# A change to a kernel

A Trainium2 kernel in raw Bass. Each change is traced through the code before it is run; then its result is given, and at the end why.

## The inputs

The reference program's inputs, by name, type and shape:

~~~text
L0_attn_x: float32 [16, 256, 128]
L0_attn_w_qkv: float32 [128, 384]
L0_attn_b_qkv: float32 [384]
L0_attn_w_fc: float32 [128, 128]
L0_attn_b_fc: float32 [128]
L0_ffn_gate_w: float32 [64, 128]
L0_ffn_gate_bias: float32 [64]
L0_ffn_Wg: float32 [64, 88, 128]
L0_ffn_Wu: float32 [64, 88, 128]
L0_ffn_Wd: float32 [64, 128, 88]
L0_ffn_Sg: float32 [176, 128]
L0_ffn_Su: float32 [176, 128]
L0_ffn_Sd: float32 [128, 176]
L0_c: float32 [16, 128]
L0_wmod: float32 [128, 768]
L1_attn_Wq: float32 [128, 128]
L1_attn_Wk: float32 [128, 128]
L1_attn_Wv: float32 [128, 128]
L1_attn_Wb: float32 [128, 16]
L1_attn_Wo: float32 [128, 128]
L1_attn_bo: float32 [128]
L1_ffn_router_w: float32 [128, 9]
L1_ffn_router_b: float32 [9]
L1_ffn_w1: float32 [8, 128, 512]
L1_ffn_w2: float32 [8, 512, 128]
L1_c: float32 [16, 128]
L1_wmod: float32 [128, 768]
~~~

## The kernel

This version passes the check below. Parts that the changes do not touch are left out, as marked.

~~~python
from contextlib import ExitStack
import numpy as np
import concourse.bass as bass
from concourse import mybir
F32 = mybir.dt.float32
BF16 = mybir.dt.bfloat16
F32R = mybir.dt.float32r
ALU = mybir.AluOpType
ACT = mybir.ActivationFunctionType
AX = mybir.AxisListType
P = 128
D = 128
BATCH, SEQ = 16, 256
TOK = BATCH * SEQ
TILES = TOK // P
HEADS, DEPTH = 16, 8
LN_EPS = 1e-5
BANK = 512
def ds(start, size):
    return bass.ds(start, size)
PARTS = 3
PAIRS = PARTS * PARTS
ROWS = PAIRS * DEPTH
ROWS_M = ROWS + PARTS
HALF = HEADS // 2
# ... lines 26 to 31 stand in the diff
    ident = T["ident"]
    w_qk, w_v, w_fc, bq_col, bk_col, bv_col = (T[k] for k in ("w_qk", "w_v", "w_fc", "bq_col", "bk_col", "bv_col"))
    ca1, sa, ga, ga_bfc = mod
    rstd, nmean = T["rstd"], T["mean"]
    with ExitStack() as ctx:
        def sb(name, shape, dt=F32):
            return ctx.enter_context(nc.sbuf_tensor(name, shape, dt))
        def sem(name):
            return ctx.enter_context(nc.semaphore(name))
        xn = sb("at_xn", [P, 2, D])
        hb = sb("at_h", [P, BUFS, SEQ])
        qk = sb("at_qk", [P, 2 * SEQ])
        rest = sb("at_rest", [P, 2 * SEQ])
        rest2 = sb("at_rest2", [P, 2 * SEQ])
        part = sb("at_part", [P, PARTS, 2 * SEQ], BF16)
        qs = sb("at_qs", [P, BUFS, HEADS, SEQ], BF16)
        ks = sb("at_ks", [P, BUFS, HEADS, SEQ], BF16)
        v1 = sb("at_v", [P, BUFS, 2, HEADS, VW])
        negm = sb("at_negm", [P, BUFS, 2, HALF, 2])
        nrow = sb("at_nrow", [HALF, SEQ])
        nrest = sb("at_nrest", [HALF, SEQ])
        nrest2 = sb("at_nrest2", [HALF, SEQ])
        nzero = sb("at_nzero", [HALF, SEQ])
        npart = sb("at_npart", [HALF, PARTS, SEQ], BF16)
        pt = sb("at_p", [P, 2 * GROUP, 2, SEQ])
        osb = sb("at_o", [P, GROUPS, SEQ])
        rden = sb("at_rden", [P, 2, HEADS])
        a_tm = sb("at_a", [P, 2, HEADS, DEPTH])
        a_fm = sb("at_afm", [P, SEQ])
        upd = sb("at_upd", [P, SEQ])
        bounce = nc.dram_tensor("qk_parts", [BUFS, 2, PARTS, DEPTH, HEADS, SEQ], BF16, kind="Internal").ap()
        nbounce = nc.dram_tensor("max_parts", [BUFS, 2, PARTS, HALF, SEQ], BF16, kind="Internal").ap()
        ps = T["psum"]
        P1, P2, OB, M0, M1 = [0, 1], [2, 3], (4, 5), 6, 7
        o_ps = ps[:, 4:6, :].rearrange("p a c -> p (a c)")
        filled = sem("at_filled")
        zero_filled = sem("at_zero_filled")
        xn_ready = sem("at_xn_ready")
        xt_done = sem("at_xt_done")
        h_ready = sem("at_h_ready")
        qk_proj = sem("at_qk_proj")
        qk_ready = sem("at_qk_ready")
        part_ready = sem("at_part_ready")
        rest_ready = sem("at_rest_ready")
        part_out = sem("at_part_out")
        stacked = sem("at_stacked")
        p1_done = sem("at_p1_done")
        max_done = sem("at_max_done")
        nrow_ready = sem("at_nrow_ready")
        nsplit = sem("at_nsplit")
        nrows_out = sem("at_nrows_out")
        nrows_in = [sem(f"at_nrows_in{i}") for i in range(2)]
        vn_done = sem("at_vn_done")
        v_ready = sem("at_v_ready")
        p2_done = sem("at_p2_done")
        exp_done = sem("at_exp_done")
        pv_done = sem("at_pv_done")
        o_ready = sem("at_o_ready")
        ot_done = sem("at_ot_done")
        rden_ready = sem("at_rden_ready")
        a_ready = sem("at_a_ready")
        at_done = sem("at_at_done")
        afm_ready = sem("at_afm_ready")
        fc_done = sem("at_fc_done")
        upd_ready = sem("at_upd_ready")
        x_added = sem("at_x_added")
        block = ctx.enter_context(nc.Block())
        def live(k):
            return {
# ... lines 101 to 112 stand in the diff
        def _(pe):
            def transpose_negm(n, k, half, bank):
                pe.wait_ge(max_done, HEADS * n + HALF * (half + 1))
# ... lines 116 to 124 stand in the diff
                        if k > 0 or h >= 2:
                            pe.wait_ge(max_done, HEADS * n + h - 1)
                        for tt in range(2):
                            mm = pe.matmul(ps[:, P1[h % 2], tt * SEQ:(tt + 1) * SEQ],
                                           qs[0:ROWS, k % BUFS, h, tt * P:(tt + 1) * P], ks[0:ROWS, k % BUFS, h, :],
                                           start=True, stop=True)
                        mm.then_inc(p1_done, 1)
                    if f["p2"]:
                        m, j = n - 1, k - 1
                        if h % HALF == 0:
                            pe.wait_ge(nrows_in[h // HALF], 16 * (m + 1))
                        if j > 0 or h >= 2:
                            pe.wait_ge(exp_done, HEADS * m + h - 1)
                        for st in range(2):
                            mm = pe.matmul(ps[:, P2[h % 2], st * SEQ:(st + 1) * SEQ],
                                           ks[0:ROWS_M, j % BUFS, h, st * P:(st + 1) * P], qs[0:ROWS_M, j % BUFS, h, :],
                                           start=True, stop=True)
                        mm.then_inc(p2_done, 1)
            def pv(m, j, g):
                pe.wait_ge(exp_done, HEADS * m + GROUP * (g + 1))
                if g == 0:
                    pe.wait_ge(v_ready, m + 1)
                    if j > 0:
                        pe.wait_ge(o_ready, m)
                for st in range(2):
                    for c in range(GROUP):
                        h = GROUP * g + c
                        mm = pe.matmul(o_ps[VW * c:VW * (c + 1), g * SEQ:(g + 1) * SEQ],
                                       v1[:, j % BUFS, st, h, :], pt[:, h % (2 * GROUP), st, :],
                                       start=(st == 0), stop=(st == 1), tile_position=(0, VW * c))
                mm.then_inc(pv_done, 1)
            def iteration(n, k):
                f = live(k)
                if f["proj"]:
                    pe.wait_ge(h_ready, n + 2)
                    if live(k - 1)["p1"]:
                        pe.wait_ge(nrow_ready, 2 * n - 1)
                    for c in range(2):
# ... lines 163 to 171 stand in the diff
                            pe.wait_ge(upd_ready, n - 2)
                        for st in range(2):
                            mm = pe.matmul(ps[:, M1, st * P:(st + 1) * P], hb[:, k % BUFS, st * P:(st + 1) * P], w_v[:],
                                           start=True, stop=True)
                    if f["p2"]:
                        if not f["p1"]:
# ... lines 178 to 183 stand in the diff
                        pe.wait_ge(a_ready, n - 2)
                        pe.wait_ge(upd_ready, n - 2)
                    if f["proj"]:
                        pe.wait_ge(qk_ready, n + 2)
                    if f["p1"] or f["p2"]:
                        pe.wait_ge(v_ready, n + 1)
                        pe.wait_ge(nrow_ready, 2 * n)
                    for tt in range(2):
                        for g in range(GROUPS):
                            mm = pe.transpose(ps[:, M0 + tt, g * P:(g + 1) * P], osb[:, g, tt * P:(tt + 1) * P], ident[:])
                    mm.then_inc(ot_done, 1)
# ... lines 195 to 200 stand in the diff
                    elif f["proj"] and k >= -1:
                        pe.wait_ge(qk_ready, n + 2)
                    if f["xn"]:
                        pe.wait_ge(xn_ready, n + 3)
                        for tt in range(2):
                            mm = pe.transpose(ps[:, M0, tt * P:(tt + 1) * P], xn[:, tt, :], ident[:])
# ... lines 207 to 213 stand in the diff
                    pe.wait_ge(a_ready, n - 1)
                    for tt in range(2):
                        mm = pe.transpose(ps[:, M1, tt * P:(tt + 1) * P],
                                          a_tm[:, tt, :, :].rearrange("p h d -> p (h d)"), ident[:])
                    mm.then_inc(at_done, 1)
                scores(n, k, 3)
                if f["p2"]:
                    pv(n - 1, k - 1, 2)
                if f["tail"]:
                    pe.wait_ge(afm_ready, n - 1)
                    pe.matmul(ps[:, M1, 0:SEQ], w_fc[:], a_fm[:], start=True, stop=True).then_inc(fc_done, 1)
            run(pe, iteration)
        @block.vector
        def _(dve):
            def maxima(n, k, g):
                if not live(k)["p1"]:
                    return
                for h in range(GROUP * g, GROUP * (g + 1)):
                    dve.wait_ge(p1_done, HEADS * n + h + 1)
                    if h == 0 and k >= 2:
                        dve.wait_ge(vn_done, n)
                    nc.vector.tensor_reduce(negm[:, k % BUFS, h // HALF, h % HALF, :],
                                            ps[:, P1[h % 2], :].rearrange("p (t s) -> p t s", t=2),
                                            AX.X, ALU.max, negate=True).then_inc(max_done, 1)
            def iteration(n, k):
                f = live(k)
                if f["xn"]:
                    if k >= -1:
                        dve.wait_ge(xt_done, n + 2)
                    for tt in range(2):
                        t = 2 * n + 4 + tt
                        ins = nc.vector.tensor_scalar(xn[:, tt, :], x_tm[:, ds(t * D, D)], nmean[:, ds(t, 1)], rstd[:, ds(t, 1)],
                                                      ALU.subtract, ALU.mult)
                    ins.then_inc(xn_ready, 1)
                if f["proj"]:
                    dve.wait_ge(qk_proj, n + 2)
                    if k >= 0:
                        dve.wait_ge(part_ready, PARTS * (n + 1))
                    nc.vector.tensor_scalar(qk[:, 0:SEQ], ps[:, M0, 0:SEQ], bq_col[:, 0:1], None, ALU.add)
                    nc.vector.tensor_scalar(qk[:, SEQ:2 * SEQ], ps[:, M0, SEQ:2 * SEQ], bk_col[:, 0:1], None, ALU.add)\
                        .then_inc(qk_ready, 1)
                maxima(n, k, 0)
                if f["proj"]:
                    dve.wait_ge(part_ready, PARTS * (n + 1) + 1)
                    nc.vector.tensor_tensor(rest[:], qk[:], part[:, 0, :], ALU.subtract).then_inc(rest_ready, 1)
                maxima(n, k, 1)
                if f["proj"]:
                    dve.wait_ge(part_ready, PARTS * (n + 1) + 2)
                    nc.vector.tensor_tensor(rest2[:], rest[:], part[:, 1, :], ALU.subtract).then_inc(rest_ready, 1)
                if f["tail"]:
                    dve.wait_ge(ot_done, n - 1)
                    ov = ps[:, 6:8, :].rearrange("p t (h c) -> p (t h) c", c=VW)
                    nc.vector.reciprocal(rden[:].rearrange("p t h -> p (t h)"), ov[:, :, DEPTH]).then_inc(rden_ready, 1)
                    dve.wait_ge(rden_ready, n - 1)
                    if k >= 3:
                        dve.wait_ge(at_done, n - 2)
                    nc.vector.tensor_tensor(a_tm[:].rearrange("p t h d -> p (t h) d"), ov[:, :, 0:DEPTH],
                                            rden[:].rearrange("p t h -> p (t h)").unsqueeze(2).broadcast_to([P, 2 * HEADS, DEPTH]),
                                            ALU.mult).then_inc(a_ready, 1)
                maxima(n, k, 2)
                maxima(n, k, 3)
            nc.vector.memset(v1[:], 0.0).then_inc(filled, 1)
            nc.vector.memset(ks[64:ROWS_M, :, :, :], 1.0).then_inc(filled, 1)
            dve.wait_ge(filled, 2)
            nc.vector.memset(v1[:, :, :, :, DEPTH], 1.0).then_inc(filled, 1)
# ... lines 279 to 286 stand in the diff
                    nc.scalar.activation(pt[:, h % (2 * GROUP), :, :].rearrange("p s t -> p (s t)"), ps[:, P2[h % 2], :],
                                         ACT.Exp, scale=float(1.0 / np.sqrt(np.float32(DEPTH)))).then_inc(exp_done, 1)
            def cut(n, k, i):
                if i == 0:
                    act.wait_ge(qk_ready, n + 2)
                    if k >= 0:
                        act.wait_ge(part_out, 32 * (n + 1))
                else:
                    act.wait_ge(rest_ready, 2 * (n + 1) + i)
                nc.scalar.activation(part[:, i, :], (qk, rest, rest2)[i][:], ACT.Copy).then_inc(part_ready, 1)
            def iteration(n, k):
                f = live(k)
# ... lines 299 to 315 stand in the diff
                if f["p2"]:
                    if not f["p1"]:
# ... lines 318 to 329 stand in the diff
                        b = n + 2
                        nc.scalar.activation(hb[:, (k + 2) % BUFS, :], ps[:, M0, 0:SEQ], ACT.Identity, bias=sa[:, ds(b, 1)],
                                             scale=ca1[:, ds(b, 1)]).then_inc(h_ready, 1)
                    if f["p1"]:
                        if k > 0:
# ... lines 335 to 341 stand in the diff
                        act.wait_ge(fc_done, n - 2)
                    nc.scalar.activation(a_fm[:], ps[:, M1, 0:SEQ], ACT.Identity, bias=bv_col[:, 0:1]).then_inc(afm_ready, 1)
                if f["p2"]:
                    exps(n - 1, k - 1, 3)
                if f["tail"]:
                    b = n - 2
                    act.wait_ge(fc_done, n - 1)
                    if k >= 3:
                        act.wait_ge(x_added, n - 2)
                    nc.scalar.activation(upd[:], ps[:, M1, 0:SEQ], ACT.Identity, bias=ga_bfc[:, ds(b, 1)],
                                         scale=ga[:, ds(b, 1)]).then_inc(upd_ready, 1)
            act.wait_ge(filled, 3)
            run(act, iteration)
        @block.gpsimd
        def _(pool):
            def split_rows(n, k, half):
                c = 5 * (2 * n + half)
                pool.wait_ge(nrow_ready, 2 * n + half + 1)
                if k > 0 or half > 0:
                    pool.wait_ge(nrows_out, 16 * (2 * n + half))
                nc.gpsimd.tensor_tensor(npart[:, 0, :], nrow[:], nzero[:], ALU.add).then_inc(nsplit, 1)
                pool.wait_ge(nsplit, c + 1)
                nc.gpsimd.tensor_tensor(nrest[:], nrow[:], npart[:, 0, :], ALU.subtract).then_inc(nsplit, 1)
                pool.wait_ge(nsplit, c + 2)
                nc.gpsimd.tensor_tensor(npart[:, 1, :], nrest[:], nzero[:], ALU.add).then_inc(nsplit, 1)
                pool.wait_ge(nsplit, c + 3)
                nc.gpsimd.tensor_tensor(nrest2[:], nrest[:], npart[:, 1, :], ALU.subtract).then_inc(nsplit, 1)
                pool.wait_ge(nsplit, c + 4)
                nc.gpsimd.tensor_tensor(npart[:, 2, :], nrest2[:], nzero[:], ALU.add).then_inc(nsplit, 1)
            def iteration(n, k):
                f = live(k)
                if f["p2"]:
                    split_rows(n - 1, k - 1, 1)
                if f["p1"]:
                    split_rows(n, k, 0)
                if f["tail"]:
                    b = n - 2
                    pool.wait_ge(upd_ready, n - 1)
                    cols = x_fm[:, ds(b * SEQ, SEQ)]
                    nc.gpsimd.tensor_tensor(cols, cols, upd[:], ALU.add).then_inc(x_added, 1)
            nc.gpsimd.memset(nzero[:], 0.0).then_inc(zero_filled, 1)
            pool.wait_ge(zero_filled, 1)
            run(pool, iteration)
        @block.sync
        def _(sp):
            def held(name, x):
                if isinstance(x, int):
                    return x
# ... lines 390 to 396 stand in the diff
                        sp.dma_start(qs[r:r + DEPTH, buf, :, :], bounce[buf, 0, a]).then_inc(stacked, 16)
# ... lines 398 to 405 stand in the diff
                f = live(k)
                buf = (k + 1) % BUFS
                split1 = held(f"split1_{k}", 10 * n)
                split0 = held(f"split0_{k}", 10 * n + 5)
                cut = held(f"cut_{k}", PARTS * (n + 2))
                rows1 = held(f"rows1_{k}", 32 * n)
                rows0 = held(f"rows0_{k}", 32 * n + 16)
# ... lines 413 to 419 stand in the diff
                    for q in range(2):
                        sp.dma_start(bounce[buf, q].rearrange("a d h t -> (d h) a t"), part[:, :, q * SEQ:(q + 1) * SEQ])\
                            .then_inc(part_out, 16)
# ... lines 423 to 431 stand in the diff
MODS = 6
def setup(nc, T, A):
    with ExitStack() as ctx:
        def sb(name, shape, dt=F32):
            return ctx.enter_context(nc.sbuf_tensor(name, shape, dt))
        def sem(name):
            return ctx.enter_context(nc.semaphore(name))
        c_fm = sb("su_c", [P, 2, BATCH])
        cs = sb("su_cs", [P, 2, BATCH])
        wmod = sb("su_wmod", [P, 2, MODS * D])
        rot = sb("su_rot", [P, 2, PI_ALL, HEADS])
        w_in = sb("su_w", [P, 2 * D])
        b_in = sb("su_b", [1, 2 * D])
        b_rot = sb("su_brot", [1, 2 * D])
        t0 = sb("su_t0", [P, PI_ALL, HEADS])
        t1 = sb("su_t1", [P, PI_ALL, HEADS])
        u0 = sb("su_u0", [1, PI_ALL, HEADS])
        u1 = sb("su_u1", [1, PI_ALL, HEADS])
        one = sb("su_one", [1, 1])
        stats = sb("su_stats", [P, TILES, 6])
        var = sb("su_var", [P, TILES])
        dm = sb("su_dm", [P, TILES])
        sg = sb("su_sg", [P, 2 * 2, BATCH])
        ab = sb("su_ab", [P, 2 * 2, BATCH])
        ps = T["psum"]
        x_in = sem("su_x_in")
        c_in = sem("su_c_in")
        w_loaded = sem("su_w_loaded")
        silu_done = sem("su_silu_done")
        mod_done = sem("su_mod_done")
        bias_done = sem("su_bias_done")
        var_ready = sem("su_var_ready")
        std_ready = sem("su_std_ready")
        step = sem("su_step")
        rot_ready = sem("su_rot_ready")
        pool_done = sem("su_pool_done")
        block = ctx.enter_context(nc.Block())
        @block.sync
        def _(sp):
            sp.dma_start(T["x_tm"][:], A["x_tm"]).then_inc(x_in, 16)
            sp.dma_start(T["x_fm"][:], A["x_fm"]).then_inc(w_loaded, 16)
            sp.wait_ge(w_loaded, 16 * 10)
            sp.dma_start(T["w_gu"][:, WG:WU], A["wg"]).then_inc(T["ffn0_loaded"], 16)
            sp.dma_start(T["w_gu"][:, WU:WD], A["wu"]).then_inc(T["ffn0_loaded"], 16)
            for name in EARLY_LOADS:
                sp.dma_start(T[name][:], A[name]).then_inc(T["ffn0_loaded"], 16)
        @block.gpsimd
        def _(pool):
            pool.memset(one[:], 1.0).then_inc(pool_done, 1)
        @block.scalar
        def _(act):
            act.dma_start(c_fm[:], A["c_fm"]).then_inc(c_in, 16)
            act.dma_start(wmod[:], A["wmod"]).then_inc(c_in, 16)
            for dst, src in ((w_in[:], A["w_qk"]), (b_in[:], A["b_qk"]), (rot[:], A["rot"]), (T["w_v"][:], A["w_v"]),
                             (T["w_fc"][:], A["w_fc"]), (T["bv_col"][:], A["b_v"]), (T["bfc_col"][:], A["b_fc"]),
                             (T["ident"][:], A["ident"]), (T["bo_col"][:], A["b_o"])):
                act.dma_start(dst, src).then_inc(w_loaded, 16)
            act.wait_ge(c_in, 32)
            nc.scalar.activation(cs[:], c_fm[:], ACT.Silu).then_inc(silu_done, 1)
            act.wait_ge(var_ready, 1)
            nc.scalar.activation(dm[:], var[:], ACT.Sqrt).then_inc(std_ready, 1)
        @block.tensor
        def _(pe):
            pe.wait_ge(silu_done, 1)
            for l in range(2):
                for m in range(MODS):
                    at = (l * MODS + m) * BATCH
                    mm = pe.matmul(ps[:, 0, at:at + BATCH], wmod[:, l, m * D:(m + 1) * D], cs[:, l, :], start=True, stop=True)
            mm.then_inc(mod_done, 1)
            pe.wait_ge(rot_ready, 1)
            pe.wait_ge(pool_done, 1)
            for c in range(2):
                mm = pe.matmul(ps[:, 1, c:c + 1], b_rot[:, c * P:(c + 1) * P], one[:], start=True, stop=True)
            mm.then_inc(bias_done, 1)
        @block.vector
        def _(dve):
            n = 0
            dve.wait_ge(x_in, 16)
            for t in range(TILES):
                ins = nc.vector.bn_stats(stats[:, t, :], T["x_tm"][:, t * D:(t + 1) * D])
# ... lines 512 to 537 left out
            m = ps[:, 0, 0:2 * MODS * BATCH].rearrange("p (l k b) -> p l k b", k=3, b=BATCH)
# ... lines 539 to 560 left out
class LayerNorm:
    def __init__(self, nc, ctx, name, T, xc, hc, nt, bank, part):
        self.nc, self.T, self.xc, self.hc, self.part = nc, T, xc, hc, part
# ... lines 564 to 613 left out
    def act_h(self, act, c):
        act.wait_ge(self.n_fm, c + 1)
        for i in range(CB):
            b = CB * c + i
            ins = self.nc.scalar.activation(self.hc[:, i * SEQ:(i + 1) * SEQ], self.ps[:, i * SEQ:(i + 1) * SEQ], ACT.Identity,
                                            bias=self.T["shift"][:, self.part, ds(b, 1)],
                                            scale=self.T["scale1"][:, self.part, ds(b, 1)])
# ... lines 621 to 623 left out
class Steps:
    def __init__(self, eng, sem, base=0):
        self.eng, self.sem, self.base, self.n = eng, sem, base, 0
    def done(self, ins, wait=True):
        ins.then_inc(self.sem, 1)
        self.n += 1
        if wait:
            self.eng.wait_ge(self.sem, self.base + self.n)
# ... lines 632 to 635 left out
EHALF = EXPERTS // 2
TAKEN = -1.0e30
def route0(nc, T, A):
    x_fm, h_fm, ps = T["x_fm"], T["h_fm"], T["psum"]
    with ExitStack() as ctx:
# ... lines 641 to 671 left out
        def _(sp):
            sp.dma_start(gate_w[:], A["gate_w"]).then_inc(loaded, 16)
            sp.dma_start(gate_b[:], A["gate_b"]).then_inc(loaded, 16)
            sp.dma_start(less[:], A["less8"]).then_inc(loaded, 16)
            routed = ROUTED_TILES * D
            sp.dma_start(T["sel"][0:PARTS * EHALF], A["sel"]).then_inc(T["ffn0_loaded"], 16)
            sp.dma_start(T["w_d"][:, 0:routed], A["wd"]).then_inc(T["ffn0_loaded"], 16)
            sp.dma_start(T["w_d"][0:SHARED_ROWS, routed:HT * D], A["sd"]).then_inc(T["ffn0_loaded"], 16)
        @block.tensor
        def _(pe):
            pe.wait_ge(loaded, 48)
            def chunk(c, first):
# ... lines 684 to 687 left out
                if not first:
# ... lines 689 to 693 left out
            with pe.Fori(1, CHUNKS) as c:
# ... lines 695 to 709 left out
            with pe.Fori(1, CHUNKS // 2) as i:
# ... lines 711 to 713 left out
        def _(act):
            def chunk(c, first):
                if not first:
                    act.wait_ge(ln.x_tm, c)
                nc.scalar.activation(xc[:], cols(x_fm, c), ACT.Copy).then_inc(xc_ready, 1)
                ln.act_std(act, c)
                if not first:
# ... lines 721 to 724 left out
            with act.Fori(1, CHUNKS) as c:
# ... lines 726 to 728 left out
            def keep(c, k):
                act.wait_ge(tr_done, c + 1)
                nc.scalar.activation(T["rw"][0:PARTS * EHALF, 0, ds(c * CHUNK, CHUNK)], ps[0:PARTS * EHALF, 2 + 2 * (k % 2), :], ACT.Copy)\
                    .then_inc(tr_kept[0], 1)
            with act.Fori(0, CHUNKS // 2) as i:
# ... lines 734 to 736 left out
        def _(dve):
# ... lines 738 to 746 left out
            with dve.Fori(0, CHUNKS) as c:
# ... lines 748 to 788 left out
            part = lambda i: parts[:, :, :, i, :].rearrange("p t g e -> p (t g) e")
            half = lambda t: t[:].rearrange("p (t e) -> p t e", e=EHALF)
            s.done(v.tensor_copy(part(0), half(w1)))
            s.done(v.tensor_tensor(half(w0), half(w1), part(0), ALU.subtract))
            s.done(v.tensor_copy(part(1), half(w0)))
            s.done(v.tensor_tensor(half(w1), half(w0), part(1), ALU.subtract))
            v.tensor_copy(part(2), half(w1)).then_inc(cut, 1)
# ... lines 796 to 799 left out
            with dve.Fori(0, CHUNKS // 2) as i:
# ... lines 801 to 843 left out
def experts(nc, T, A, out):
# ... lines 845 to 847 left out
    with ExitStack() as ctx:
# ... lines 849 to 939 left out
        V_SLOT = {22: (0, 0, 0), 23: (0, 0, 1), 25: (0, 1, 0), 26: (0, 1, 1),
# ... lines 941 to 955 left out
        def run(eng, block0, block1):
            for c in range(3):
                block0(c, c)
            with eng.Fori(3, CHUNKS - 1) as c:
# ... lines 960 to 963 left out
            with eng.Fori(PEELED1, CHUNKS) as q:
# ... lines 965 to 976 left out
        def part(at):
            return weights_at(T, at, P, "_r")
        @block.sync
        def _(sp):
            sp.wait_ge(wl_done, HT * (CHUNKS - 1) + T1)
            sp.dma_start(weights_at(T, w1_low(0), T1 * P), A["w1"]).then_inc(T["ffn1_loaded"], 16)
            sp.dma_start(weights_at(T, w2_low(0), T1 * P), A["w2"]).then_inc(T["ffn1_loaded"], 16)
            for c in range(CHUNKS):
                sp.wait_ge(x_done, c + 1)
                sp.dma_start(cols(out, c), cols(x_fm, c)).then_inc(stored, 16)
            sp.wait_ge(stored, 16 * CHUNKS)
        @block.tensor
        def _(pe):
            pe.wait_ge(T["ffn0_loaded"], 16 * FFN0_LOADS)
            def three(out, w_hi, w_lo, x_hi, x_lo, first=True, last=True):
                pe.matmul(out, w_hi, x_hi, start=first, stop=False)
# ... lines 993 to 1002 left out
            def tile(c, j, k):
# ... lines 1004 to 1016 left out
                elif k > 0 and j == 1:
# ... lines 1018 to 1083 left out
            def down1(c, j, k):
# ... lines 1085 to 1093 left out
                mm = three(ps[:, ACC, :], part(w2_high(j)), part(w2_low(j)), m_hi[:, s, :], m_lo[:, s, :], j == 0, j == T1 - 1)
                if j == T1 - 1:
                    mm.then_inc(acc1_done, 1)
            def up1(c, j, k):
# ... lines 1098 to 1110 left out
                three(ps[:, HB[j % 2], :], part(w1_high(j)), part(w1_low(j)), h_hi[:], h_lo[:]).then_inc(up1_done, 1)
            def block1(c, k):
                for j in range(T1):
# ... lines 1114 to 1123 left out
                    elif j >= LAG1:
                        down1(c, j - LAG1, k)
                    elif k > 0:
# ... lines 1127 to 1134 left out
                    elif j > 0 and j % F1T == 0:
# ... lines 1136 to 1140 left out
        def _(act):
            a = nc.scalar.activation
            def h_high(n, c):
                a(h_hi[:], cols(h_fm, c), ACT.Copy).then_inc(hh_done, 1)
            def weights_high(j):
                a(w_ring[:, slot(j), 0, :, 0:rows(j)], gate_up(j), ACT.Copy).then_inc(wh_done, 1)
            def w1_highs(j):
# ... lines 1148 to 1151 left out
                a(part(w1_high(j)), weights_at(T, w1_low(j), P), ACT.Copy).then_inc(w1h_done, 1)
            def jobs(c, k, j):
                f = live(k)
                if f["a"]:
                    m = c - 1
                    if j == 3:
                        act.wait_ge(x_new, m + 1)
                        a(cols(x_fm, m), xc[:], ACT.Copy).then_inc(x_kept, 1)
# ... lines 1160 to 1165 left out
                    if 12 <= j < 12 + CT:
# ... lines 1167 to 1174 left out
                        a(vv[:, t, :], side[:, 2 * D:3 * D], ACT.Copy)
                        a(beta[:, t, :], side[:, 3 * D:QKV1], ACT.Copy).then_inc(pr_kept, 1)
# ... lines 1177 to 1179 left out
                if f["b"]:
                    m = c - 2
                    if j == 17:
                        act.wait_ge(yt_done, m + 1)
                        a(y_fm[:], side, ACT.Copy).then_inc(yfm_done, 1)
# ... lines 1185 to 1191 left out
                    if j == 23:
                        act.wait_ge(xb_done, m + 1)
                        a(cols(x_fm, m), xc[:], ACT.Copy).then_inc(xb_kept, 1)
# ... lines 1195 to 1201 left out
                    if j == 40:
                        act.wait_ge(g1t_done, m + 1)
                        a(g1[0:PARTS * E1, ds(m * CHUNK, CHUNK)], side[0:PARTS * E1, :], ACT.Copy).then_inc(g1_kept, 1)
# ... lines 1205 to 1219 left out
            def hidden_high(c, j):
                act.wait_ge(m_done, T1 * c + j + 1)
                a(m_hi[:, j % RING1, :], hm[:, j % 2, :], ACT.Copy).then_inc(mh_done, 1)
            def block1(c, k):
                for j in range(T1):
# ... lines 1225 to 1234 left out
                    if k == 0:
# ... lines 1236 to 1239 left out
                        for i in w2_tiles(j):
                            a(part(w2_high(i)), weights_at(T, w2_low(i), P), ACT.Copy).then_inc(w2h_done, 1)
                    if j > 0:
                        hidden_high(c, j - 1)
                    elif k > 0:
# ... lines 1245 to 1253 left out
        def _(dve):
# ... lines 1255 to 1263 left out
            def low_of(low, high, high_done, low_done, j):
                dve.wait_ge(high_done, j + 1)
                v.tensor_tensor(part(low(j)), weights_at(T, low(j), P), part(high(j)).bitcast(F32), ALU.subtract).then_inc(low_done, 1)
            def product_sum(out, z, half):
                at = slice(half * D // 2, (half + 1) * D // 2)
                return v.tensor_reduce(out[:, at], prod[:, z].rearrange("p h v k -> p (h v) k")[:, at], AX.X, ALU.add)
            def y_sum(m, s, z, half):
                dve.wait_ge(pool_step, pool_at(m, s, QUERY[z]))
                product_sum(y_tm[:, LT * s + z, :], z, half).then_inc(y_done, 1)
# ... lines 1273 to 1306 left out
            def jobs(c, k, j):
                f = live(k)
                if f["a"]:
# ... lines 1310 to 1334 left out
                    if j in V_SLOT:
                        s, z, half = V_SLOT[j]
                        dve.wait_ge(pool_step, pool_at(m, s, KEY[z]))
                        product_sum(vbar[:, z, :], z, half).then_inc(vbar_done, 1)
# ... lines 1339 to 1401 left out
            def block1(c, k):
                for j in range(T1):
# ... lines 1404 to 1418 left out
                    elif k > 0:
# ... lines 1420 to 1433 left out
        def _(pool):
# ... lines 1435 to 1439 left out
            heads = lambda ap: ap.rearrange("p (h v) -> p h v", v=DEPTH)
            def chunk(m, first):
# ... lines 1442 to 1450 left out
                for s in range(CB):
                    at = base + NORM + PRODUCTS * s
                    for z in range(LT):
                        if not (first and s == 0):
                            pool.wait_ge(y_done, 2 * (CT * m + LT * s - LT + z + 1))
                        tt(prod[:, z], state[:, z], tall(phi[:, 1, LT * s + z]), ALU.mult).then_inc(pool_step, 1)
                    for z in range(LT):
# ... lines 1458 to 1462 left out
                        tt(heads(uz), heads(uz), beta[:, t, :].unsqueeze(2).broadcast_to([P, HEADS, DEPTH]), ALU.mult).then_inc(u_step, 1)
                        pool.wait_ge(u_step, 2 * (CT * m + t) + 2)
                        tt(prod[:, z], wide(heads(uz)), tall(key), ALU.mult).then_inc(pool_step, 1)
# ... lines 1466 to 1471 left out
            with pool.Fori(1, CHUNKS) as m:
# ... lines 1473 to 1476 left out
def adaln_two_blocks(nc, *args):
    A, out = dict(zip(NAMES, args[:-1])), args[-1]
    with ExitStack() as ctx:
# ... lines 1480 to 1484 left out
        for name, shape in dict(x_fm=[P, TOK], h_fm=[P, TOK], ident=[P, P], bq_col=[P, 1], bk_col=[P, 1], bv_col=[P, 1],
                                bfc_col=[P, 1], bo_col=[P, 1], shift=[P, 4, BATCH], scale1=[P, 4, BATCH], gate=[P, 4, BATCH],
                                ga_bfc=[P, BATCH], ga_bo=[P, BATCH], wqkv=[P, QKV1], wo=[P, D], wr=[P, E1], b_r1=[P, E1],
# ... lines 1488 to 1492 left out
        T["psum"] = ctx.enter_context(nc.psum_tensor("psum", [P, 8, BANK], F32))
# ... lines 1494 to 1497 left out
        with ExitStack() as first:
            for name, shape in dict(mean=[P, TILES], rstd=[P, TILES], w_qk=[P, 2 * D], w_v=[P, D], w_fc=[P, D]).items():
                sb(name, shape, scope=first)
# ... lines 1501 to 1553 left out
def kernel(**inputs):
# ... lines 1555 to 1564 left out
    return np.ascontiguousarray(np.asarray(r.results[0]["out"]).T).reshape(BATCH, SEQ, D)
~~~

## The check

Each version is built for the chip and then run in the instruction-level simulator with its race detector on. The run must end, and the outputs must be finite and agree with the reference within bounds. A version can fail by a data race, a semaphore race, a deadlock, NaN or inf, wrong values, a read of memory that it has not written, or a refusal by the build. The simulator fills memory that was never written with NaN and refuses most reads of bytes that still belong to an earlier tile.

## Change 1, to the kernel above

~~~diff
--- before.py
+++ after.py
@@ -26,6 +26,7 @@
 GROUP = 4
 GROUPS = HEADS // GROUP
 BUFS = 3
+PEELED = 5
 STACK_DMAS = PARTS * PARTS + PARTS
 VW = 32
 def attention(nc, T, x_fm, x_tm, mod):
@@ -101,12 +102,15 @@
                 "xn": 0 <= k + 2 < BATCH, "proj": 0 <= k + 1 < BATCH, "p1": 0 <= k < BATCH,
                 "p2": 0 <= k - 1 < BATCH, "tail": 0 <= k - 2 < BATCH,
             }
+        def heads(g, part=None):
+            first = GROUP * g + (GROUP // 2 if part == 1 else 0)
+            return range(first, first + (GROUP if part is None else GROUP // 2))
         def run(eng, iteration):
-            for n in range(-2, 2):
+            for n in range(-2, PEELED):
                 iteration(n, n)
-            with eng.Fori(0, (BATCH - 4) // BUFS) as i:
-                for k in range(BUFS):
-                    iteration(BUFS * i + 2 + k, 2 + k)
+            with eng.Fori(0, (BATCH - 2 - PEELED) // BUFS) as i:
+                for k in range(PEELED, PEELED + BUFS):
+                    iteration(BUFS * i + k, k)
             for n in range(BATCH - 2, BATCH + 2):
                 iteration(n, n)
         @block.tensor
@@ -116,9 +120,9 @@
                 for tt in range(2):
                     mm = pe.transpose(ps[0:HALF, bank, SEQ + tt * P:SEQ + (tt + 1) * P], negm[:, k % BUFS, half, :, tt], ident[:])
                 return mm
-            def scores(n, k, g):
+            def scores(n, k, g, part=None):
                 f = live(k)
-                for h in range(GROUP * g, GROUP * (g + 1)):
+                for h in heads(g, part):
                     if f["p1"]:
                         if h == 0:
                             pe.wait_ge(stacked, 16 * STACK_DMAS * (n + 1))
@@ -163,9 +167,7 @@
                         mm = pe.matmul(ps[:, M0, c * SEQ:(c + 1) * SEQ], w_qk[:, c * P:(c + 1) * P], hb[:, (k + 1) % BUFS, :],
                                        start=True, stop=True)
                     mm.then_inc(qk_proj, 1)
-                scores(n, k, 0)
-                if f["tail"]:
-                    pv(n - 2, k - 2, GROUPS - 1)
+                scores(n, k, 0, 0)
                 if f["p1"] or f["p2"]:
                     if f["p1"]:
                         if k >= 3:
@@ -178,6 +180,9 @@
                             pe.wait_ge(upd_ready, n - 2)
                         mm = transpose_negm(n - 1, k - 1, 1, M1)
                     mm.then_inc(vn_done, 1)
+                if f["tail"]:
+                    pv(n - 2, k - 2, GROUPS - 1)
+                scores(n, k, 0, 1)
                 if f["tail"]:
                     pe.wait_ge(o_ready, n - 1)
                     if k >= 3:
@@ -195,6 +200,7 @@
                 scores(n, k, 1)
                 if f["p2"]:
                     pv(n - 1, k - 1, 0)
+                scores(n, k, 2, 0)
                 if f["p1"] or f["xn"]:
                     if f["tail"]:
                         pe.wait_ge(a_ready, n - 1)
@@ -207,7 +213,7 @@
                     if f["p1"]:
                         mm = transpose_negm(n, k, 0, M0)
                     mm.then_inc(xt_done, 1)
-                scores(n, k, 2)
+                scores(n, k, 2, 1)
                 if f["p2"]:
                     pv(n - 1, k - 1, 1)
                 if f["tail"]:
@@ -279,8 +285,8 @@
             run(dve, iteration)
         @block.scalar
         def _(act):
-            def exps(n, k, g):
-                for h in range(GROUP * g, GROUP * (g + 1)):
+            def exps(n, k, g, part=None):
+                for h in heads(g, part):
                     act.wait_ge(p2_done, HEADS * n + h + 1)
                     if h % GROUP == 0 and (k > 0 or g >= 2):
                         act.wait_ge(pv_done, GROUPS * n + g - 1)
@@ -299,17 +305,12 @@
                 if f["proj"]:
                     cut(n, k, 0)
                 if f["p2"]:
-                    exps(n - 1, k - 1, 0)
-                if f["tail"]:
-                    act.wait_ge(pv_done, GROUPS * (n - 1))
-                    if k >= 3:
-                        act.wait_ge(ot_done, n - 2)
-                    nc.scalar.activation(osb[:].rearrange("p g t -> p (g t)"), o_ps, ACT.Copy).then_inc(o_ready, 1)
+                    exps(n - 1, k - 1, 0, 0)
                 if f["p1"] or f["p2"]:
                     act.wait_ge(vn_done, n + 1)
                 if f["p1"]:
-                    if k >= 2:
-                        act.wait_ge(pv_done, GROUPS * (n - 1))
+                    if k >= 3:
+                        act.wait_ge(pv_done, GROUPS * (n - 2))
                     nc.scalar.activation(v1[:, k % BUFS, :, :, 0:DEPTH],
                                          ps[:, M1, 0:SEQ].rearrange("p (s h d) -> p s h d", s=2, d=DEPTH), ACT.Copy)\
                         .then_inc(v_ready, 1)
@@ -318,12 +319,21 @@
                         nc.scalar.sem_inc(v_ready, 1)
                     act.wait_ge(nsplit, 5 * (2 * n - 1))
                     nc.scalar.activation(nrow[:], ps[0:HALF, M1, SEQ:2 * SEQ], ACT.Copy).then_inc(nrow_ready, 1)
+                if f["tail"]:
+                    act.wait_ge(pv_done, GROUPS * (n - 1))
+                    if k >= 3:
+                        act.wait_ge(ot_done, n - 2)
+                    nc.scalar.activation(osb[:].rearrange("p g t -> p (g t)"), o_ps, ACT.Copy).then_inc(o_ready, 1)
+                if f["p2"]:
+                    exps(n - 1, k - 1, 0, 1)
                 if f["proj"]:
                     cut(n, k, 1)
                 if f["p2"]:
                     exps(n - 1, k - 1, 1)
                 if f["proj"]:
                     cut(n, k, 2)
+                if f["p2"]:
+                    exps(n - 1, k - 1, 2, 0)
                 if f["p1"] or f["xn"]:
                     act.wait_ge(xt_done, n + 3)
                     if f["xn"]:
@@ -335,7 +345,7 @@
                             act.wait_ge(nsplit, 5 * 2 * n)
                         nc.scalar.activation(nrow[:], ps[0:HALF, M0, SEQ:2 * SEQ], ACT.Copy).then_inc(nrow_ready, 1)
                 if f["p2"]:
-                    exps(n - 1, k - 1, 2)
+                    exps(n - 1, k - 1, 2, 1)
                 if f["tail"]:
                     act.wait_ge(at_done, n - 1)
                     if k >= 3:
@@ -390,7 +400,7 @@
                 r = sp.alloc_register(name)
                 sp.reg_mov(r, x)
                 return sp.snap(r)
-            def load_stacks(buf):
+            def load_stacks(buf, between):
                 for a in range(PARTS):
                     for b in range(PARTS):
                         r = DEPTH * (PARTS * a + b)
@@ -398,8 +408,11 @@
                     r = DEPTH * PARTS * a
                     sp.dma_start(ks[r:r + DEPTH * PARTS, buf, :, :],
                                  bounce[buf, 1].rearrange("b d h t -> (b d) h t")).then_inc(stacked, 16)
+                    between[a]()
+            def store_rows(buf, half, split):
+                sp.wait_ge(nsplit, split)
+                sp.dma_start(nbounce[buf, half].rearrange("i h t -> h i t"), npart[:]).then_inc(nrows_out, 16)
             def load_rows(buf, half, out):
-                sp.dma_start(nbounce[buf, half].rearrange("i h t -> h i t"), npart[:]).then_inc(nrows_out, 16)
                 sp.wait_ge(nrows_out, out)
                 sp.dma_start(qs[ROWS:ROWS_M, buf, HALF * half:HALF * (half + 1), :], nbounce[buf, half]).then_inc(nrows_in[half], 16)
             def iteration(n, k):
@@ -413,7 +426,7 @@
                 seen = held(f"seen_{k}", HEADS * n + 1)
                 out = held(f"out_{k}", 32 * (n + 2))
                 if f["p2"]:
-                    sp.wait_ge(nsplit, split1)
+                    store_rows((k - 1) % BUFS, 1, split1)
                     load_rows((k - 1) % BUFS, 1, rows1)
                 if f["proj"]:
                     sp.wait_ge(part_ready, cut)
@@ -423,9 +436,13 @@
                     if f["p1"]:
                         sp.wait_ge(p1_done, seen)
                     sp.wait_ge(part_out, out)
-                    load_stacks(buf)
-                if f["p1"]:
-                    sp.wait_ge(nsplit, split0)
+                    nothing = lambda: None
+                    if f["p1"]:
+                        load_stacks(buf, (nothing, lambda: store_rows(k % BUFS, 0, split0), lambda: load_rows(k % BUFS, 0, rows0)))
+                    else:
+                        load_stacks(buf, (nothing, nothing, nothing))
+                elif f["p1"]:
+                    store_rows(k % BUFS, 0, split0)
                     load_rows(k % BUFS, 0, rows0)
             sp.wait_ge(filled, 3)
             run(sp, iteration)
~~~

### Trace

1. The hunks in order.
- `PEELED = 5`: new constant.
- `run`: peels n = -2..4, then loops with k = 5..7. `heads(g, part)` is new.
- PE `scores`: takes a part (range only).
- PE early iteration: order becomes scores(0,0), V projection and `transpose_negm` into M1 (bank 7), `pv(n-2, 3)` into bank 5, scores(0,1).
- PE middle: scores(2,0) moves before the xt block, scores(2,1) after.
- ACT `exps`: takes a part.
- ACT early: the `osb` copy moves behind the v1 and `nrow` copies. The v1 wait becomes `k >= 3`, `pv_done >= 4(n-2)`.
- ACT: exps(0,1) follows `osb`; exps(2,0) comes before xt, exps(2,1) after.
- SP: `load_rows` is split into `store_rows` and `load_rows`; the half 0 store is called between stack loads. Touches `npart`, `nbounce`, `qs`, `nsplit`, `nrows_out`, `nrows_in`, `stacked`.

2. Does the loop cover every batch once? The prologue runs -2..4. `(16 - 2 - 5) // 3` = 3 trips give n = 3i + k = 5,6,7; 8,9,10; 11,12,13. The epilogue runs 14..17. Since n - k is a multiple of 3, `k % BUFS` equals n % 3. For k = 5..7 every `live` flag is true, and n = 13 gives n+2 = 15, a valid batch. Thresholds such as `k >= 3` have the same truth for n as for k. Closed.

3. Do the halves cover each head once? heads(0,0) = 0,1; heads(0,1) = 2,3; heads(2,0) = 8,9; heads(2,1) = 10,11. The gates `h == 0`, `h % HALF == 0` and `h % GROUP == 0` fall in part 0, which always runs first. Closed.

4. Is v1 overwritten while `pv` reads it? ACT at iteration n writes slot n % 3, while the moved `pv(n-2, k-2, 3)` reads slot (n-2) % 3. At n = 5 these are slots 2 and 0. The previous owner of slot 2 is batch 2, whose four groups end at `pv_done` = 12. The new wait `pv_done >= GROUPS * (n - 2)` is 12. At n = 3 it is 4, the end of batch 0. At n = 0..2 each slot is fresh, with the memsets covered by `act.wait_ge(filled, 3)`. The weaker wait is exact.

5. Does M1 still have its readers finished before the earlier write? For k >= 3 PE waits `upd_ready >= n-2`, the count after iteration n-1's `upd` read of bank 7. At k = 1, PE has passed `h_ready >= 3`. ACT posts that in iteration 0 after its v1 copy, and the ACT queue is strict FIFO. At k = 2 the corresponding `h_ready >= 4` and `nrow_ready >= 3` come after iteration 1's M1 reads. The removed predecessor `pv(0, 3)` was not the only ordering. At k = 16 the `upd_ready` line under `if not f["p1"]` remains. Closed.

6. Does the M1 content survive until ACT reads it? PE next writes M1 in the tail transposes, behind `v_ready >= n+1` and `nrow_ready >= 2n`. Both copies now come earlier on ACT. At n = 5, `nrow_ready` after half 1 of batch 4 is 10 = 2n. In iterations without a tail, the next M1 write is covered by step 5.

7. Are banks 4 and 5 safe with `osb` delayed? The moved pv(n-2, 3) writes the last quarter. The previous `osb` copy, of batch n-3, was waited for by pv(n-2, 0) with `o_ready >= n-2`. The new copy waits `pv_done >= 4(n-1)`, which is pv(n-2, 3). The next writer, pv(n-1, 0), waits `o_ready >= n-1`. No PE write falls inside the read. `osb` itself is guarded by `ot_done >= n-2`. Closed.

8. Can PE and ACT block each other in the first part? Take n = 5, m = 4. PE heads 0,1 of p2 need `exp_done` of at most 64, already reached. ACT exps(0,0) waits `pv_done >= 15`, which pv(3, 2) gave in iteration 4, and brings `exp_done` to 66. PE needs `max_done >= 80` for the negm transpose, from the previous vector iteration. Then pv(3, 3) needs `exp_done >= 64`. Heads 2,3 need 65 and 66. ACT passes vn, waits `nsplit >= 45` (half 0 of batch 4), copies `osb` at `pv_done` 16, then runs exps(0,1). PE next waits `o_ready >= 4`, already on its way. No cycle.

9. Is there a cycle at scores(2,0)? PE head 8 needs `max_done >= 87` and head 9 needs 88, both from maxima group 1. That group precedes the vector tail. P2 head 8 needs `exp_done >= 71`, head 9 needs 72. ACT exps(4, 1) gives 72 before cut 2. Cut 1 needs `rest_ready` after maxima group 0; cut 2 needs it after group 1; PE has issued both groups. ACT exps(2,0) waits `pv_done >= 17`, and pv(4, 0) precedes scores(2,0) on PE. Only then does ACT wait for `xt_done`. PE's xt wait `a_ready >= 4` depends on `ot_done`, already posted. Scores(2,1) then need `exp_done` 73 and 74, supplied by exps(2,0). Open.

10. The piece left in step 9 is `nrows_in[1] >= 16(m+1)` = 80 at head 8. SP iteration 5 starts with `store_rows` half 1, waiting `nsplit >= 50`. Pool reaches 50 after `nrow_ready >= 10`, posted in the early ACT block, and `nrows_out >= 144`. That last is the half 0 store of batch 4, made by SP in iteration 4. `load_rows` then waits `nrows_out >= 160`. None of it depends on PE past vn, so step 9 closes.

11. Can the store inside `load_stacks` stall the stacks for ever? At iteration 5, after a = 0 and 1, SP waits `nsplit >= 55`. That requires `nrow_ready >= 11`, from `transpose_negm(5, 0)`, needing `max_done >= 88`, plus `nrows_out >= 160` from the same SP iteration's start. Nothing there needs batch 6's stacks. The third group follows and completes 12 DMAs, so PE's `stacked >= 192(n+1)` is the full sum. `seen` = 81 means p1 head 0 of batch 5 has finished, hence the prior stack wait has passed and batch 3's p2 matmuls are complete; MATMULs complete in program order. Slot 0 is therefore free.

12. Are the row DMAs ordered? The write of `nbounce` is followed by `sp.wait_ge(nrows_out, out)` before the read: 32n+16 for half 0, 32n for half 1, the exact totals. The Trainium skill's DMA page says full completion counts order dependent DMAs, whereas a shared queue does not. Only one store is in flight, since Pool waits for the prior total before cutting `npart` again. Stack DMAs write rows 0..71 of slot (n+1) % 3; row loads write 72..74 of slot n % 3 or (n-1) % 3. These are disjoint.

13. Edge iterations on SP: k = -1 passes three empty callables. k = 15 has p1 without proj and takes the `elif`. k = 16 runs only half 1. The lambdas are called at once with `split0` and `rows0` already held. There are no new buffers or operand forms, so space and legality do not change.

14. Are score banks and pt slots still double-buffered? Head h waits for `max_done` and `exp_done` of head h-2. The h = 8 wait on pv(m, 0) also covers slots 2 and 3 used later by heads 10 and 11. `hb[(k+2) % 3]` is rewritten after `xt_done`, past the V projection that read it. Closed.

15. No fault remains. The riskiest new access is the v1 write moved ahead of pv(n-2, 3); three slots and `pv_done >= GROUPS * (n - 2)` close it. The riskiest wait is the half 0 store inside the stack loads, closed by step 11. The forecast is a pass, with small residue for the omitted lines.

Verdict before the run: it passes the check (chance of passing: 90 in 100).

### Result

The version passed the check.

## Why change 1 passed

A near version failed with a data race:

~~~text
PsumBankConflict: PSUM bank conflict (core 0): PE WRITE(psum) and the earlier Activation READ(psum) both use PSUM bank 7, partitions 0-31, and nothing orders them: the earlier instruction is Activation instruction #125 and engine PE is only synchronized with Activation instructions through #124.
Prior Instruction I-2635 : ACT Activation out=[dt.float32@at_upd_set:[[256, 128], [1, 256]]] in=[dt.float32@psum_set+3584:[[4096, 128], [1, 256]], dt.float32@ga_bfc_set:R[Activation_tmp_2631][[16, 128], [1, 1]], dt.float32@gate_set:R[Activation_tmp_2633][[64, 128], [1, 1]], 0] func=ActivationFunctionType.Identity  update:S[at_upd_ready]++1
[cut]
~~~

From that version to this one:

~~~diff
--- before.py
+++ after.py
@@ -27,4 +27,5 @@
 GROUPS = HEADS // GROUP
 BUFS = 3
+PEELED = 5
 STACK_DMAS = PARTS * PARTS + PARTS
 VW = 32
@@ -106,9 +107,9 @@
             return range(first, first + (GROUP if part is None else GROUP // 2))
         def run(eng, iteration):
-            for n in range(-2, 2):
+            for n in range(-2, PEELED):
                 iteration(n, n)
-            with eng.Fori(0, (BATCH - 4) // BUFS) as i:
-                for k in range(BUFS):
-                    iteration(BUFS * i + 2 + k, 2 + k)
+            with eng.Fori(0, (BATCH - 2 - PEELED) // BUFS) as i:
+                for k in range(PEELED, PEELED + BUFS):
+                    iteration(BUFS * i + k, k)
             for n in range(BATCH - 2, BATCH + 2):
                 iteration(n, n)
@@ -309,6 +310,6 @@
                     act.wait_ge(vn_done, n + 1)
                 if f["p1"]:
-                    if k >= 2:
-                        act.wait_ge(pv_done, GROUPS * (n - 1))
+                    if k >= 3:
+                        act.wait_ge(pv_done, GROUPS * (n - 2))
                     nc.scalar.activation(v1[:, k % BUFS, :, :, 0:DEPTH],
                                          ps[:, M1, 0:SEQ].rearrange("p (s h d) -> p s h d", s=2, d=DEPTH), ACT.Copy)\
~~~

The delicate place is PSUM bank 7 (`M1`). ACT's `upd` copy closes iteration n-1 by reading it, and PE's V projection overwrites it early in iteration n.

Before the change, all of `scores(n, k, 0)` came first. Its head 2 waits `exp_done >= 16m + 1` with m = n-1, an exp that ACT issues after `upd`. Now only heads 0 and 1 come first. They need at most `exp_done` 16m, which ACT reaches just before `upd`. The explicit `pe.wait_ge(upd_ready, n - 2)` under `if k >= 3` must therefore carry the order.

In the near version the loop body used k = 2, 3, 4. At k = 2 that wait was not emitted, although n was also 5, 8 and 11. The message fits: the earlier instruction, #125, is the ACT read that updates `at_upd_ready`, and PE is synchronized only through #124, likely the last exp. The PE write is likely the V projection at n = 5.

`PEELED = 5` makes the body k = 5, 6, 7, so the wait is always emitted. The peeled n = 2 has no earlier `upd`, and n = 3 and 4 take the guard.

The rule comes from the message: accesses by two engines to one bank and quadrant (here bank 7, partitions 0-31) must be ordered. The Trainium skill's PSUM page likewise calls for semaphore guards by bank and quadrant.

The trace in hindsight. The forecast was right. Steps 2 and 5 decided it: step 2 shows that thresholds in k agree with n in the new loop, and step 5 shows that `upd_ready >= n-2` counts iteration n-1's `upd`. At n = 5 that is 3, the `upd` of batch 2. Step 5 did not name the older cover, the `exp_done` wait of head 2, whose move makes the guard essential. The counts in steps 8 to 11 recompute: 65 and 66, 71 to 74, 80, 144, 160, 55 and 192. The run settles for the simulator the doubt about a PE, ACT and SP cycle, and the omitted lines that step 15 allowed for. Chip behaviour is not run.

To carry over. When work moves ahead of instructions whose waits ordered it by chance, check that its explicit wait is emitted for every peeled and looped iteration that has an earlier access for that wait to order, with guards on k evaluated for the k values of the loop body and not for n.
